# A change to a kernel

A Trainium2 kernel in raw Bass. Each change is traced through the code before it is run; then its result is given, and at the end why.

## The inputs

From the reference program:

~~~python
kernel_name = 'mk_adaln_ffn_d2_seqx_r2_a3fd0e'
~~~

The reference program's inputs, by name, type and shape:

~~~text
x: float32 [32, 128, 2048]
itok_B_3_7: int32 [32]
itok_B_0_7: int32 [32]
itok_B_2182_4065: int32 [32]
_lenS: int32 [32]
L0_cond_A: float32 [8, 2048, 16]
L0_cond_B: float32 [8, 16, 2048]
L0_ffn_up: float32 [16, 128, 512]
L0_ffn_down: float32 [16, 512, 128]
L0_ffn_perm: int32 [2048]
L1_cond_W_sess: float32 [8, 128, 256]
L1_cond_b_sess: float32 [8, 256]
L1_cond_W2: float32 [256, 128]
L1_cond_b2: float32 [128]
L1_ffn_qweight: int32 [2048, 1536]
L1_ffn_weight_scale: float32 [2048, 1]
L1_ffn_weight_zero_point: float32 [2048, 1]
L1_ffn_bias: float32 [2048]
~~~

## The kernel

This version passes the check below. Parts that the changes do not touch are left out, as marked.

~~~python
from contextlib import ExitStack
import numpy as np
import concourse.bass as bass
from concourse import mybir
# ... lines 5 to 10 stand in the diff
P = 128
B, C, D = 32, 128, 2048
NA, R = 8, 16
H, M = 16, 512
NS, HID = 8, 256
NK = D // P
GB = 4
GT = GB * C
NG = B // GB
HQ = 4
NQ = H // HQ
MT = M // P
KG = 7 * R
NIT = NQ * NG
# ... lines 25 to 30 stand in the diff
    if isinstance(i, int) and not 0 <= i2 < LAST:
        return None
# ... lines 33 to 44 stand in the diff
def build(nc, xT, adown, bdown, up, down, w_sess, b_sess, w2, b2, qw, dense, perm, perm_row,
          adapter, session, chan_len, time_len, ident, expand, rows, out):
    with ExitStack() as top:
        def sem(name):
            return top.enter_context(nc.semaphore(name))
        def sb(ctx, name, shape, dt):
            return ctx.enter_context(nc.sbuf_tensor(name, shape, dt))
# ... lines 52 to 58 stand in the diff
        rows_sb = sb(top, "rows_sb", [P, 2], F32)
        perm_sb = sb(top, "perm_sb", [P, NK], I32)
        shift = sb(top, "shift", [P, NK], I32)
        ysum = sb(top, "ysum", [P, STEPS], F32)
        dense_sb = sb(top, "dense_sb", [P, 3, NK], F32)
        nzero = sb(top, "nzero", [P, NK], F32)
        st01 = ExitStack()
        x_idx = sb(st01, "x_idx", [P, NIT, HQ], I32)
# ... lines 67 to 73 stand in the diff
        w2l = sb(st01, "w2l", [P, 2, P], F32R)
        dwt = sb(st01, "dwt", [P, HQ, 2, MT, P], F32R)
        gw = sb(st01, "gw", [P, HQ, NA, M], BF16)
        bxw = sb(st01, "bxw", [P, 2, GT], BF16)
        xt = sb(st01, "xt", [P, 2, HQ, GT], F32)
        psum = top.enter_context(nc.psum_tensor("psum", [P, 8, 512], F32))
        s_small = sem("small_loaded")
        s_tab = sem("tables_ready")
        s_up = sem("up_loaded")
# ... lines 83 to 95 stand in the diff
        s_bsp = sem("bx_split")
        s_bst = sem("bx_stored")
# ... lines 98 to 105 stand in the diff
        s_ph1 = sem("stage0_done")
        st0 = ExitStack()
        up_sb = sb(st0, "up_sb", [P, 2, M], F32)
# ... lines 109 to 130 stand in the diff
        cl_i = sb(st0, "cl_i", [P, B], I32)
        tl_i = sb(st0, "tl_i", [P, B], I32)
        pr_i = sb(st0, "pr_i", [P, D], I32)
        bs_sb = sb(st0, "bs_sb", [P, 2, NS], F32)
        seq = sb(st0, "seq", [P, NS, B], F32)
        pmod = sb(st0, "pmod", [P, NK], I32)
        st0.close()
        st1 = ExitStack()
        xch_ = sb(st1, "x1c_h", [P, 2, GB, HQ * P], F32R)
# ... lines 140 to 152 stand in the diff
        DN, TX, YP, TY = (psum[:, b, :] for b in range(4, 8))
# ... lines 154 to 160 stand in the diff
        s_idx = sem("step_idx_ready")
        s_u = sem("hidden_product")
        s_gl = sem("gelu_done")
        s_gs = sem("gelu_split")
        s_dn = sem("down_product")
        s_x1 = sem("x1_ready")
        s_tx = sem("x1_turned")
# ... lines 168 to 170 left out
        s_gl1 = sem("mixer_gelu")
        s_gh1 = sem("mixer_high")
        s_gs1 = sem("mixer_split")
        s_m2 = sem("y_product")
        s_yb = sem("y_bias_added")
# ... lines 176 to 182 stand in the diff
        yr = sb(st2, "yr", [P, 4, GT], F32)
        yh = sb(st2, "yh", [P, 4, GT], F32R)
        yl = sb(st2, "yl", [P, 4, GT], F32R)
        ones = sb(st2, "ones", [P, P], F32)
# ... lines 187 to 213 left out
        def wait_y_used(eng, g, half, k):
            hh = 2 * g + half
            if k >= 4:
                wait(eng, s_yu, hh * (NK - 1) + k - 3)
            elif not (isinstance(hh, int) and hh == 0):
                if k < 3:
                    eng.wait_ge(s_yu, (hh - 1) * (NK - 1) + k + NK - 3)
# ... lines 221 to 225 left out
        def _(sp):
            for dst, src in ((perm_sb, perm), (ad_i, adapter), (se_i, session), (cl_i, chan_len),
                             (tl_i, time_len), (rows_sb, rows), (ident_sb, ident),
                             (expand_sb, expand), (pr_i, perm_row), (b2_sb, b2)):
                sp.dma_start(dst[:], src[:]).then_inc(s_small, 16)
            sp.dma_start(bs_sb[:].rearrange("p a b -> p (a b)"), b_sess[:]).then_inc(s_small, 16)
            sp.dma_start(dense_sb[:].rearrange("p a b -> p (a b)"), dense[:]).then_inc(s_small, 16)
            sp.dma_start(w2raw[:].rearrange("p a b -> p (a b)"), w2[:]).then_inc(s_small, 16)
# ... lines 234 to 258 stand in the diff
            for q in range(NQ):
                for hq in range(HQ):
                    h = q * HQ + hq
# ... lines 262 to 287 stand in the diff
            def load_half(g, half):
                for k in range(NK):
                    n = k % 4
                    it = g + NG * (k // HQ)
                    it = it if isinstance(it, int) else sp.snap(it)
                    wait(sp, s_ysp, (2 * g + half) * NK + k - 3)
                    sp.dma_start(yr[:, n, :],
                                 y_dram[bass.ds(it, 1), :, k % HQ, :].rearrange("o p t -> (o p) t")).then_inc(s_yld[n], 16)
                    if 6 <= k < 14 and not (isinstance(g, int) and g == 0 and half == 0):
                        load_x1(g, half, k - 6)
            def load_x1(g, half, n):
                row = g * D + (half - 1) * 8 * P + n * P
                row = row if isinstance(row, int) else sp.snap(row)
                if n == 0 and isinstance(g, int):
                    sp.wait_ge(s_qf, NK)
                wait(sp, s_o, (2 * g + half - 1) * 8 + n - 3)
                sp.dma_start(x1r[:, n % 4, :], x1_dram[bass.ds(row, P), :]).then_inc(s_x1l[n % 4], 16)
# ... lines 305 to 311 left out
            for n in range(8):
                sp.wait_ge(s_os[n], 16 * NG * 2)
        @block.gpsimd
        def _(pool):
            pool.wait_ge(s_small, SMALL)
            for k in range(NK):
                nc.gpsimd.indirect_dma_start(
                    arow[:, k, :], None, adown[:],
                    bass.IndirectOffsetOnAxis(ap=perm_sb[:, k:k + 1], axis=0)).then_inc(s_apg, 16)
            pool.wait_ge(s_apg, 16 * NK)
            pool.wait_ge(s_tab, 1)
            def gather_x(it, par, n):
                nc.gpsimd.tensor_copy(sx_idx[:, par, :], x_idx[:, bass.ds(it, 1), :].rearrange("p o h -> p (o h)")).then_inc(s_idx, 1)
                pool.wait_ge(s_idx, n)
                pool.sem_inc(s_seen, 1)
                for hq in range(HQ):
                    nc.gpsimd.indirect_dma_start(
                        xt[:, par, hq, :], None, xT[:],
                        bass.IndirectOffsetOnAxis(ap=sx_idx[:, par, hq:hq + 1], axis=0)).then_inc(s_xld[par], 16)
            def gather_w(it, par, n):
                nc.gpsimd.tensor_copy(sw_idx[:, par, :], w_idx[:, bass.ds(it, 1), :].rearrange("p o h -> p (o h)")).then_inc(s_idx, 1)
                pool.wait_ge(s_idx, n)
                pool.sem_inc(s_seen, 1)
                for b in range(GB):
# ... lines 336 to 372 stand in the diff
            pool.wait_ge(s_ph2, 4)
            for k in range(NK):
                wait(pool, s_qf, k - 1)
                nc.gpsimd.indirect_dma_start(
                    qraw[:, k % 2, :], None, qw[:],
                    bass.IndirectOffsetOnAxis(ap=perm_sb[:, k:k + 1], axis=0)).then_inc(s_q[k % 2], 16)
            with pool.Fori(0, 2 * NG) as hh:
                for n in range(8):
                    row = pool.snap(hh * 8 * P + n * P)
                    pool.wait_ge(s_o, hh * 8 + n + 1)
                    pool.sem_inc(s_seen, 1)
                    pool.dma_start(out[bass.ds(row, P), :], dt_[:, n, :]).then_inc(s_os[n], 16)
# ... lines 385 to 416 stand in the diff
            chosen = [None] * GB
            def hidden(i, k, part):
                u = U[(k + part) % 2]
                for m in range(2):
                    for b in range(GB):
                        col = (2 * part + m) * P
                        g_tile = gw[0:KG, k % HQ, bass.ds(chosen[b], 1), col:col + P].rearrange("p o m -> p (o m)")
# ... lines 424 to 430 stand in the diff
                if now:
                    if k % HQ == 0:
                        for b in range(GB):
                            col = (2 * i + k // HQ) * GB + b
# ... lines 435 to 438 left out
                    wait(pe, s_gl, 2 * s)
                    hidden(i, k, 0)
                if tx:
                    j = UNROLL * tx[0] + tx[1]
                    pe.wait_ge(s_x1, j + 1)
                    wait(pe, s_xl, j)
                    for b in range(GB):
                        mm = nc.tensor.transpose(TX[:, b * C:(b + 1) * C],
                                                 xt[:, tx[1] // HQ, tx[1] % HQ, b * C:(b + 1) * C], ident_sb[:])
                    mm.then_inc(s_tx, 1)
                if now:
# ... lines 450 to 460 stand in the diff
                    for m in range(MT):
                        for w, a in ((0, ah), (1, ah), (0, al)):
                            mm = nc.tensor.matmul(DN, dwt[:, hq, w, m, :], a[:, dn[1] % 2, m // 2, m % 2, :],
                                                  start=(n == 0), stop=(n == 3 * MT - 1))
                            n += 1
                    mm.then_inc(s_dn, 1)
                if ty:
# ... lines 468 to 476 stand in the diff
                    if b == 0:
                        pe.wait_ge(s_wld[par], 16 * GB * (m1[0] + 1))
                        pe.wait_ge(s_xl, v + GB)
                    if now:
                        pe.wait_ge(s_gl, 2 * s + 1)
                    else:
                        pe.wait_ge(s_gl, 2 * STEPS)
                        pe.wait_ge(s_gl1, v - 1)
                    u = U[k % 2]
                    for x in range(2):
                        n = 0
                        for w, a in ((0, xch_), (1, xch_), (0, xcl_)):
                            mm = nc.tensor.matmul(u[:, x, :], ws[:, par, b, w, x * P:(x + 1) * P],
                                                  a[:, par, b, :], start=(n == 0), stop=(n == 2))
                            n += 1
                    mm.then_inc(s_m1, 1)
                if m2:
# ... lines 494 to 503 stand in the diff
            pe.sem_inc(s_m2, CREDIT)
            step_loop(pe, step, 8)
            pe.sem_inc(s_ph2, 1)
            pe.wait_ge(s_ph2, 4)
            for b in range(B):
                pe.wait_ge(s_sd, b + 2)
                bank = b // GB
                mm = nc.tensor.matmul(psum[:, bank, b % GB * C:(b % GB + 1) * C], ones[:], sdiag[:, b % 2, :],
                                      start=True, stop=True)
                mm.then_inc(s_sm, 1)
            def dense_group(g):
                for half in range(2):
                    for k in range(NK):
                        pe.wait_ge(s_qf, k + 1)
                        pe.wait_ge(s_ysp, g * 2 * NK + half * NK + k + 1)
                        for n in range(8):
                            if k == 0:
                                if half == 0 and isinstance(g, int):
                                    pe.wait_ge(s_se, n + 1)
                                else:
                                    pe.wait_ge(s_t, g * NK + half * 8 + n - 7)
# ... lines 525 to 527 left out
                            mm = nc.tensor.matmul(psum[:, n, :], q_sb[:, k, col:col + P], yl[:, k % 4, :],
                                                  start=False, stop=(k == NK - 1))
                            if k == NK - 1:
                                mm.then_inc(s_acc, 1)
                            elif n == 7:
                                mm.then_inc(s_yu, 1)
# ... lines 534 to 537 left out
        def _(act):
            act.wait_ge(s_wsp, 1)
            act.dma_start(ws_dram[0:NS * C, :].rearrange("(s c) h -> c s h", c=C),
                          wsp[:].rearrange("p s x h -> p s (x h)").bitcast(F32)).then_inc(s_wst, 16)
            act.dma_start(ws_dram[NS * C:NS * C + 1, :], zrow[:]).then_inc(s_wst, 16)
            def prepare(g):
# ... lines 544 to 573 stand in the diff
                s = UNROLL * i + k
                wait(act, s_dn, s - 1)
# ... lines 576 to 582 stand in the diff
                if now:
                    act.wait_ge(s_u, 2 * s + 1)
                    gelu(i, k, 0)
                if tx:
                    j = UNROLL * tx[0] + tx[1]
                    act.wait_ge(s_tx, j + 1)
                    if tx[1] % HQ == 0:
                        wait(act, s_m1, j - HQ)
                    dst = xch_[:, tx[1] // HQ, :, tx[1] % HQ * P:(tx[1] % HQ + 1) * P]
                    nc.scalar.activation(dst, TX.rearrange("p (b t) -> p b t", b=GB), ACT.Copy).then_inc(s_xh, 1)
                if now:
                    act.wait_ge(s_u, 2 * s + 2)
                    gelu(i, k, 1)
# ... lines 596 to 603 stand in the diff
                    wait(act, s_gs1, v)
                    b = UNROLL * (m1[0] % (NG // 2)) + m1[1]
                    for x in range(2):
                        a = nc.scalar.activation(raw[:, 2, x, :], U[k % 2][:, x, :], ACT.Gelu,
                                                 bias=bias_v[:, x, bass.ds(b, 1)])
                    a.then_inc(s_gl1, 1)
# ... lines 610 to 627 stand in the diff
                act.wait_ge(s_sm, GB * (bank + 1))
                nc.scalar.activation(sum_sb[:, bank, :], psum[:, bank, :], ACT.Copy).then_inc(s_se, 1)
            def unpack(k):
                act.wait_ge(s_qb, k + 1)
                nc.scalar.activation(q_sb[:, k, :], qraw[:, k % 2, :], ACT.Copy).then_inc(s_qf, 1)
            def y_high(g, half, k):
                act.wait_ge(s_yld[k % 4], 16 * (8 * g + 4 * half + k // 4 + 1))
                wait_y_used(act, g, half, k)
                nc.scalar.activation(yh[:, k % 4, :], yr[:, k % 4, :], ACT.Copy).then_inc(s_yh, 1)
# ... lines 637 to 659 left out
        def _(dve):
# ... lines 661 to 690 left out
            v.tensor_tensor(wsp[:, :, 1, :], wraw[:], wsp[:, :, 0, :].bitcast(F32), ALU.subtract).then_inc(s_wsp, 1)
# ... lines 692 to 701 left out
            v.tensor_copy(seq[:, 0, :], seq[:, 1, :]).then_inc(s_tab, 1)
            dve.wait_ge(s_tab, 1)
            dve.wait_ge(s_apg, 16 * NK)
            base = done
# ... lines 706 to 755 stand in the diff
                    wait(dve, s_ty, v3)
                    b = UNROLL * (ym_item[0] % (NG // 2)) + ym_item[1]
# ... lines 758 to 763 stand in the diff
                    low(k % 2, 0, s_gs)
                if tx:
                    j = UNROLL * tx[0] + tx[1]
                    dve.wait_ge(s_xh, j + 1)
                    cols = slice(tx[1] % HQ * P, (tx[1] % HQ + 1) * P)
                    par = tx[1] // HQ
                    v.tensor_tensor(xcl_[:, par, :, cols], TX.rearrange("p (b t) -> p b t", b=GB),
                                    xch_[:, par, :, cols].bitcast(F32), ALU.subtract).then_inc(s_xl, 1)
# ... lines 772 to 783 stand in the diff
            dve.sem_inc(s_ph2, 1)
            dve.wait_ge(s_ph2, 4)
            v.memset(ones[:], 1.0).then_inc(s_sd, 1)
            n_tot = 0
            ys = ysum[:].rearrange("p (q b) -> p q b", b=B)
            for a, b in ((ys[:, 0, :], ys[:, 1, :]), (ytot[:], ys[:, 2, :]), (ytot[:], ys[:, 3, :])):
                v.tensor_tensor(ytot[:], a, b, ALU.add).then_inc(s_tot, 1)
                n_tot += 1
                dve.wait_ge(s_tot, n_tot)
            for b in range(B):
                wait(dve, s_sm, b - 1)
                v.tensor_scalar(sdiag[:, b % 2, :], ident_sb[:], ytot[:, b:b + 1], None, ALU.mult).then_inc(s_sd, 1)
# ... lines 796 to 799 left out
            def y_low(g, half, k):
                dve.wait_ge(s_yh, (2 * g + half) * NK + k + 1)
                v.tensor_tensor(yl[:, k % 4, :], yr[:, k % 4, :], yh[:, k % 4, :].bitcast(F32),
                                ALU.subtract).then_inc(s_ysp, 1)
            def zero_point(g, half):
                last_g = g - 1 if half == 0 else g
                for n in range(8):
                    nn = 8 * (1 - half) + n
                    dve.wait_ge(s_acc, (2 * g + half - 1) * 8 + n + 1)
                    wait(dve, s_os[n], 16 * (2 * g + half - 1))
# ... lines 810 to 880 left out
~~~

## The check

Each version is built for the chip and then run in the instruction-level simulator with its race detector on. The run must end, and the outputs must be finite and agree with the reference within bounds. A version can fail by a data race, a semaphore race, a deadlock, NaN or inf, wrong values, a read of memory that it has not written, or a refusal by the build. The simulator fills memory that was never written with NaN and refuses most reads of bytes that still belong to an earlier tile. The race detector takes semaphore waits and drains, with what follows from them, as order. Queue order serves between TensorE's matmuls and transposes, except in the row-tile case below; on another engine it does not order a compute instruction's write after an earlier compute instruction's read, whatever the distance. It also counts as data races, when nothing orders them, two engines on one PSUM bank and 32-partition quadrant, reads included; two matmuls from different row tiles of one tiling mode into one bank and quadrant; and two Pool instructions in which different Q7 cores both read or both write the same 16 partitions, the cores being counted from each operand's start partition. A wait on an engine's compute instruction covers its earlier compute instructions. Most reads of SBUF or PSUM bytes last written under another tensor's name are refused, padding included.

## Change 1, to the kernel above

~~~diff
--- before.py
+++ after.py
@@ -5,6 +5,7 @@
 F32 = mybir.dt.float32
 F32R = mybir.dt.float32r
 BF16 = mybir.dt.bfloat16
+F16 = mybir.dt.float16
 I32 = mybir.dt.int32
 ALU = mybir.AluOpType
 ACT = mybir.ActivationFunctionType
@@ -25,6 +26,8 @@
 STEPS = NIT * HQ
 UNROLL = 8
 LAST = STEPS // UNROLL
+AHEAD = 2
+KC = NK // HQ
 CREDIT = 1
 def earlier(i, k, lag):
     i2, k2 = i + (k - lag) // UNROLL, (k - lag) % UNROLL
@@ -33,12 +36,15 @@
     return i2, k2
 def step_loop(engine, body, tail):
     for k in range(UNROLL):
-        body(0, k)
-    with engine.Fori(1, LAST) as i:
+        body(0, k, k // HQ + AHEAD)
+    with engine.Fori(1, (NG - AHEAD) // 2) as i:
         for k in range(UNROLL):
-            body(i, k)
+            body(i, k, 2 * i + (k // HQ + AHEAD))
+    with engine.Fori((NG - AHEAD) // 2, LAST) as i:
+        for k in range(UNROLL):
+            body(i, k, None)
     for k in range(tail):
-        body(LAST, k)
+        body(LAST, k, None)
 def wait(engine, sem, count):
     if not (isinstance(count, int) and count <= 0):
         engine.wait_ge(sem, count)
@@ -52,7 +58,6 @@
         g_dram = nc.dram_tensor("g_parts", [H, 3, R, NA, M], BF16).ap()
         bx_dram = nc.dram_tensor("bx_parts", [NG, P, GT], BF16).ap()
         ws_dram = nc.dram_tensor("ws_parts", [NS * C + 1, 2 * HID], F32).ap()
-        dw_dram = nc.dram_tensor("down_parts", [H, P, 2 * MT * P], F32).ap()
         y_dram = nc.dram_tensor("y_rows", [NIT, P, HQ, GT], F32).ap()
         x1_dram = nc.dram_tensor("x1_rows", [NG * D, GT], F32).ap()
         ident_sb = sb(top, "ident_sb", [P, P], F32)
@@ -67,7 +72,7 @@
         w_idx = sb(st01, "w_idx", [P, NIT, GB], I32)
         ad_v = sb(st01, "ad_v", [P, NIT, GB], I32)
         time_f = sb(st01, "time_f", [P, B], F32)
-        permrow_f = sb(st01, "permrow_f", [P, D], F32)
+        permrow_f = sb(st01, "permrow_f", [P, D], F16)
         bias_v = sb(st01, "bias_v", [P, 2, B], F32)
         b2_sb = sb(st01, "b2_sb", [P, 1], F32)
         w2h = sb(st01, "w2h", [P, 2, P], F32R)
@@ -83,13 +88,15 @@
         s_bld = sem("b_loaded")
         s_apg = sem("a_rows_loaded")
         s_acol = sem("a_tiles_picked")
-        s_xc = [sem(f"x_chunk_loaded{c}") for c in range(4)]
+        s_xc = [sem(f"x_chunk_loaded{c}") for c in range(2)]
         s_xcu = sem("x_chunk_used")
         s_draw = sem("down_loaded")
+        s_dpart = sem("down_part_made")
         s_gmm = sem("g_product")
         s_ghi = sem("g_high")
         s_gsp = sem("g_split")
         s_gst = sem("g_stored")
+        s_bxa = sem("bx_chunk_added")
         s_bxe = sem("bx_copied")
         s_sel = sem("select_ready")
         s_bxs = sem("bx_selected")
@@ -98,8 +105,6 @@
         s_wsp = sem("w_split")
         s_wst = sem("w_stored")
         s_dhi = sem("down_high")
-        s_dsp = sem("down_split")
-        s_dst = sem("down_stored")
         s_dv = sem("vector_step")
         s_bmid = sem("bx_middle")
         s_tot = sem("y_totals")
@@ -109,22 +114,13 @@
         arow = sb(st0, "arow", [P, NK, P], F32)
         acol = sb(st0, "acol", [P, 2, P], F32)
         zrow = sb(st0, "zrow", [1, 2 * HID], F32)
-        bcol = sb(st0, "bcol", [P, NK, P], F32)
-        xch = sb(st0, "xch", [P, 4, 4, GT], F32)
         gpart = sb(st0, "gpart", [P, 3, 2, M], BF16)
         grest = sb(st0, "grest", [P, 2, M], F32)
-        bx_sb = sb(st0, "bx_sb", [P, GT], F32)
-        bxp = sb(st0, "bxp", [P, 3, GT], BF16)
-        bxrest = sb(st0, "bxrest", [P, GT], F32)
-        sel = sb(st0, "sel", [P, GB, P], F32)
-        expand_sb = sb(st0, "expand_sb", [P, P], F32)
-        amask = sb(st0, "amask", [P, B], F32)
         cmask = sb(st0, "cmask", [P, B], F32)
         w_row = sb(st0, "w_row", [P, 2, B], F32)
         wraw = sb(st0, "wraw", [P, NS, HID], F32)
         wsp = sb(st0, "wsp", [P, NS, 2, HID], F32R)
-        draw = sb(st0, "draw", [P, 2, MT * P], F32)
-        dsp = sb(st0, "dsp", [P, 2, 2, MT * P], F32R)
+        draw0 = sb(st0, "draw0", [P, HQ, MT * P], F32)
         w2raw = sb(st0, "w2raw", [P, 2, P], F32)
         ad_i = sb(st0, "ad_i", [P, B], I32)
         se_i = sb(st0, "se_i", [P, B], I32)
@@ -140,13 +136,27 @@
         xcl_ = sb(st1, "x1c_l", [P, 2, GB, HQ * P], F32R)
         ws = sb(st1, "ws", [P, 2, GB, 2, HID], F32R)
         raw = sb(st1, "act_raw", [P, 3, 2, 512], F32)
-        ah = sb(st1, "act_h", [P, 2, 3, 2, 512], F32R)
-        al = sb(st1, "act_l", [P, 2, 3, 2, 512], F32R)
+        ah = sb(st1, "act_h", [P, 2, 2, 2, 512], F32R)
+        al = sb(st1, "act_l", [P, 2, 2, 2, 512], F32R)
+        mh = sb(st1, "mixer_h", [P, 2, 512], F32R)
+        ml = sb(st1, "mixer_l", [P, 2, 512], F32R)
         yb = sb(st1, "y_biased", [P, 512], F32)
         ym = sb(st1, "y_masked", [P, 512], F32)
-        yt = sb(st1, "y_turned", [P, 2, HQ, P], F32)
+        yt = sb(st1, "y_turned", [P, HQ, P], F32)
         sx_idx = sb(st1, "step_x_idx", [P, 2, HQ], I32)
         sw_idx = sb(st1, "step_w_idx", [P, 2, GB], I32)
+        stb = ExitStack()
+        bcol = sb(stb, "bcol", [P, NK, P], F32)
+        xch = sb(stb, "xch", [P, 2, KC // 2, GT], F32)
+        bx_sb = sb(stb, "bx_sb", [P, GT], F32)
+        bxp = sb(stb, "bxp", [P, 3, GT], BF16)
+        sel = sb(stb, "sel", [P, GB, P], F32)
+        expand_sb = sb(stb, "expand_sb", [P, P], F32)
+        amask = sb(stb, "amask", [P, B], F32)
+        stb.close()
+        stc = ExitStack()
+        draw = sb(stc, "draw", [P, HQ, MT * P], F32)
+        stc.close()
         st1.close()
         st01.close()
         U = [psum[:, 0:2, :], psum[:, 2:4, :]]
@@ -154,7 +164,7 @@
         s_gld = [sem(f"g_loaded{n}") for n in range(HQ)]
         s_bld1 = [sem(f"bx_loaded{n}") for n in range(2)]
         s_wld = [sem(f"w_loaded{n}") for n in range(2)]
-        s_dld = [sem(f"down_parts_loaded{n}") for n in range(HQ)]
+        s_dld = sem("down_parts_ready")
         s_xld = [sem(f"x_rows_loaded{n}") for n in range(2)]
         s_x1st = [sem(f"x1_rows_stored{n}") for n in range(2)]
         s_seen = sem("pool_waited")
@@ -176,7 +186,7 @@
         s_ym = sem("y_mask_applied")
         s_ty = sem("y_turned_product")
         s_ye = sem("y_turned_copied")
-        s_yst = [sem(f"y_stored{n}") for n in range(2)]
+        s_yst = sem("y_stored")
         st2 = ExitStack()
         q_sb = sb(st2, "q_sb", [P, NK, D], F32R)
         sum_sb = sb(st2, "sum_sb", [P, NG, GT], F32)
@@ -234,25 +244,33 @@
             sp.dma_start(wraw[:], w_sess[:].rearrange("(s c) h -> c s h", c=C)).then_inc(s_small, 16)
             sp.dma_start(bcol[:], bdown.rearrange("(k p) r -> p k r", p=P)).then_inc(s_bld, 16)
             def load_chunk(g, c):
-                src = xT[bass.ds(g * D + c * 4 * P, 4 * P), :].rearrange("(k p) t -> p k t", p=P)
-                sp.dma_start(xch[:, c, :, :], src).then_inc(s_xc[c], 16)
-            def load_weights(g):
+                for h in range(2):
+                    row = g * D + (c * KC + h * (KC // 2)) * P
+                    row = row if isinstance(row, int) else sp.snap(row)
+                    wait(sp, s_xcu, 2 * (HQ * g + c) + h - 1)
+                    sp.dma_start(xch[:, h, :, :],
+                                 xT[bass.ds(row, KC // 2 * P), :].rearrange("(k p) t -> p k t", p=P)).then_inc(s_xc[h], 16)
+            def load_up(g):
+                g = g if isinstance(g, int) else sp.snap(g)
+                wait(sp, s_gmm, g)
                 sp.dma_start(up_sb[:].rearrange("p h m -> p (h m)"),
                              up[:, bass.ds(g * 2 * M, 2 * M)]).then_inc(s_up, 16)
-                sp.dma_start(draw[:].rearrange("p a m -> p (a m)"),
-                             down[:, bass.ds(g * 2 * MT * P, 2 * MT * P)]).then_inc(s_draw, 16)
-            load_weights(0)
-            for c in range(4):
+            def load_down(q, dst):
+                sp.dma_start(dst[:].rearrange("p a m -> p (a m)"),
+                             down[:, q * HQ * MT * P:(q + 1) * HQ * MT * P]).then_inc(s_draw, 16)
+            load_up(0)
+            load_chunk(0, 0)
+            load_down(0, draw0)
+            for c in range(1, HQ):
                 load_chunk(0, c)
-            with sp.Fori(1, NG) as g:
-                sp.wait_ge(s_gmm, g)
-                sp.wait_ge(s_dsp, g)
-                load_weights(g)
-                for c in range(4):
-                    sp.wait_ge(s_xcu, 4 * g - 3 + c)
-                    load_chunk(g, c)
-            def load_bx(g, par, free):
+            load_up(1)
+            for c in range(HQ):
+                load_chunk(1, c)
+            with sp.Fori(2, H // 2) as g:
+                load_up(g)
+            def load_bx(g, par, free, stored):
                 g = g if isinstance(g, int) else sp.snap(g)
+                wait(sp, s_bst, stored)
                 wait(sp, s_u, free)
                 sp.dma_start(bxw[:, par, :],
                              bx_dram[bass.ds(g, 1), :, :].rearrange("o p m -> (o p) m")).then_inc(s_bld1[par], 16)
@@ -262,26 +280,31 @@
                     wait(sp, s_u, 2 * (STEPS // NQ * q - HQ + 1 + hq) if q else 0)
                     if h % 2 == 0:
                         sp.wait_ge(s_gst, 48 * (h // 2 + 1))
-                        sp.wait_ge(s_dst, 16 * (h // 2 + 1))
                     for rep in range(4):
                         parts, lo, n = ((0, 2), 2 * R * rep, 2 * R) if rep < 3 else ((2, 3), 6 * R, R)
                         sp.dma_start(gw[lo:lo + n, hq, :, :].rearrange("p a m -> p (a m)"),
                                      g_dram[h, parts[0]:parts[1], :, :, :].rearrange("x r a m -> (x r) (a m)")).then_inc(s_gld[hq], 16)
-                    wait(sp, s_dn, (STEPS // NQ * q - HQ + 1 + hq) if q else 0)
-                    sp.dma_start(dwt[:, hq, :, :, :].rearrange("p x m d -> p (x m d)").bitcast(F32),
-                                 dw_dram[h, :, :]).then_inc(s_dld[hq], 16)
                 def iteration(j, par):
                     it = NG * q + 2 * j + par
                     if not (isinstance(j, int) and it == NIT - 1):
-                        load_bx((2 * j + par + 1) % NG, 1 - par, 2 * HQ * it)
+                        last = isinstance(j, int) and j == NG // 2 - 1 and par == 1
+                        load_bx((2 * j + par + 1) % NG, 1 - par, 2 * HQ * it, 0 if q or last else 64 * (it + 2))
+                    if q == 0 and not (isinstance(j, int) and j == NG // 2 - 1):
+                        for c in range(HQ):
+                            load_chunk(it + AHEAD, c)
                 if q == 0:
-                    sp.wait_ge(s_bst, 64 * NG)
-                    load_bx(0, 0, 0)
+                    load_bx(0, 0, 0, 64)
                 iteration(0, 0)
                 iteration(0, 1)
                 with sp.Fori(1, NG // 2 - 1) as j:
                     iteration(j, 0)
                     iteration(j, 1)
+                if q + 1 < NQ:
+                    if q == 0:
+                        sp.wait_ge(s_bst, 64 * NG)
+                    else:
+                        sp.wait_ge(s_dld, HQ * (q + 1))
+                    load_down(q + 1, draw)
                 iteration(NG // 2 - 1, 0)
                 iteration(NG // 2 - 1, 1)
             sp.wait_ge(s_ph2, 4)
@@ -336,37 +359,56 @@
                     nc.gpsimd.indirect_dma_start(
                         ws[:, par, b, :, :].rearrange("p x h -> p (x h)").bitcast(F32), None, ws_dram[:],
                         bass.IndirectOffsetOnAxis(ap=sw_idx[:, par, b:b + 1], axis=0)).then_inc(s_wld[par], 16)
-            def scatter_x1(it, par):
-                for hq in range(HQ):
-                    pool.wait_ge(s_x1, HQ * it + hq + 1)
-                    pool.sem_inc(s_seen, 1)
-                    nc.gpsimd.indirect_dma_start(
-                        x1_dram[:], bass.IndirectOffsetOnAxis(ap=sx_idx[:, par, hq:hq + 1], axis=0),
-                        xt[:, par, hq, :], None).then_inc(s_x1st[par], 16)
+            def scatter_x1(it, par, hq):
+                pool.wait_ge(s_x1, HQ * it + hq + 1)
+                pool.sem_inc(s_seen, 1)
+                nc.gpsimd.indirect_dma_start(
+                    x1_dram[:], bass.IndirectOffsetOnAxis(ap=sx_idx[:, par, hq:hq + 1], axis=0),
+                    xt[:, par, hq, :], None).then_inc(s_x1st[par], 16)
             pool.sem_inc(s_ph1, 1)
             gather_x(0, 0, 1)
             gather_x(1, 1, 2)
             enter_stage1(pool)
             pool.wait_ge(s_wst, 32)
             gather_w(0, 0, 3)
-            def iteration(it, par, first):
-                scatter_x1(it, par)
+            def down_parts(q, hq):
+                pool.wait_ge(s_draw, 16 * (q + 1))
+                nc.gpsimd.tensor_copy(dwt[:, hq, 0, :, :].rearrange("p m d -> p (m d)"), draw[:, hq, :]).then_inc(s_dpart, 1)
+                pool.wait_ge(s_dpart, (q - 1) * HQ + hq + 1)
+                nc.gpsimd.tensor_tensor(dwt[:, hq, 1, :, :].rearrange("p m d -> p (m d)"), draw[:, hq, :],
+                                        dwt[:, hq, 0, :, :].rearrange("p m d -> p (m d)").bitcast(F32),
+                                        ALU.subtract).then_inc(s_dld, 1)
+            def iteration(it, par, quad):
+                for hq in range(HQ):
+                    scatter_x1(it, par, hq)
+                    if quad is not None and quad + 1 < NQ:
+                        down_parts(quad + 1, hq)
                 if not (isinstance(it, int) and it >= NIT - 2):
                     pool.wait_ge(s_tx, HQ * (it + 1))
-                    pool.wait_ge(s_x1st[par], 16 * HQ * (first + 1))
+                    pool.wait_ge(s_x1st[par], 16 * HQ * ((it - par) // 2 + 1))
                     pool.sem_inc(s_seen, 1)
                     gather_x(it + 2, par, 2 * it + 4)
                 if not (isinstance(it, int) and it == NIT - 1):
                     wait(pool, s_m1, HQ * it)
                     pool.sem_inc(s_seen, 1)
                     gather_w(it + 1, 1 - par, 2 * it + 5 if not (isinstance(it, int) and it >= NIT - 2) else 2 * NIT)
-            iteration(0, 0, 0)
-            iteration(1, 1, 0)
-            with pool.Fori(1, NIT // 2 - 1) as j:
-                iteration(2 * j, 0, j)
-                iteration(2 * j + 1, 1, j)
-            iteration(NIT - 2, 0, 0)
-            iteration(NIT - 1, 1, 0)
+            def store_bx(g):
+                pool.wait_ge(s_bsp, g + 1)
+                pool.sem_inc(s_seen, 1)
+                for lo, part in ((0, 0), (32, 1), (64, 2), (96, 0)):
+                    pool.dma_start(bx_dram[bass.ds(g, 1), lo:lo + 32, :].rearrange("o p t -> (o p) t"),
+                                   bxp[lo:lo + 32, part, :]).then_inc(s_bst, 16)
+            for q in range(NQ):
+                def pair(j):
+                    for par in range(2):
+                        it = NG * q + 2 * j + par
+                        iteration(it, par, q if isinstance(j, int) and j == NG // 2 - 1 and par == 1 else None)
+                        if q == 0 and not (isinstance(j, int) and j == NG // 2 - 1):
+                            store_bx(it + AHEAD)
+                pair(0)
+                with pool.Fori(1, NG // 2 - 1) as j:
+                    pair(j)
+                pair(NG // 2 - 1)
             for par in range(2):
                 pool.wait_ge(s_x1st[par], 16 * HQ * NIT // 2)
             pool.sem_inc(s_ph2, 1)
@@ -385,32 +427,40 @@
         @block.tensor
         def _(pe):
             pe.wait_ge(s_bld, 16)
-            def adapter_rows(g):
+            def weights(g):
                 pe.wait_ge(s_up, 16 * g + 16)
                 pe.wait_ge(s_acol, g + 1)
                 wait(pe, s_gsp, g)
                 for n in range(2):
                     mm = nc.tensor.matmul(psum[:, n, :], acol[:, n, :], up_sb[:, n, :], start=True, stop=True)
                 mm.then_inc(s_gmm, 1)
-                wait(pe, s_bxe, g)
-                for k in range(NK):
-                    if k % 4 == 0:
-                        pe.wait_ge(s_xc[k // 4], 16 * g + 16)
-                    mm = nc.tensor.matmul(psum[:, 2, :], bcol[:, k, :], xch[:, k // 4, k % 4, :],
-                                          start=(k == 0), stop=(k == NK - 1))
-                    if k % 4 == 3:
+            def bx_chunk(g, c):
+                n = HQ * g + c
+                wait(pe, s_bxa, n)
+                for k in range(KC):
+                    h = k // (KC // 2)
+                    if k % (KC // 2) == 0:
+                        pe.wait_ge(s_xc[h], 16 * (n + 1))
+                    mm = nc.tensor.matmul(TY, bcol[:, c * KC + k, :], xch[:, h, k % (KC // 2), :],
+                                          start=(k == 0), stop=(k == KC - 1))
+                    if k % (KC // 2) == KC // 2 - 1:
                         mm.then_inc(s_xcu, 1)
-                pe.wait_ge(s_bxe, g + 1)
+            def bx_select(g):
+                pe.wait_ge(s_bxa, HQ * (g + 1))
                 pe.wait_ge(s_sel, g + 1)
-                wait(pe, s_bsp, g)
                 for b in range(GB):
-                    mm = nc.tensor.matmul(psum[:, 3, b * C:(b + 1) * C], sel[:, b, :],
+                    mm = nc.tensor.matmul(YP[:, b * C:(b + 1) * C], sel[:, b, :],
                                           bx_sb[:, b * C:(b + 1) * C], start=True, stop=True)
                 mm.then_inc(s_bxs, 1)
-            adapter_rows(0)
-            with pe.Fori(1, NG) as g:
-                adapter_rows(g)
-            pe.wait_ge(s_bsp, NG)
+            for g in range(AHEAD):
+                weights(g)
+                for c in range(HQ):
+                    bx_chunk(g, c)
+                bx_select(g)
+                pe.wait_ge(s_bxe, g + 1)
+            with pe.Fori(AHEAD, H // 2) as g:
+                weights(g)
+            pe.wait_ge(s_gsp, H // 2)
             pe.sem_inc(s_ph1, 1)
             enter_stage1(pe)
             adapters = ad_v[0:1, :, :].rearrange("p i b -> p (i b)")
@@ -424,7 +474,7 @@
                         mm = nc.tensor.matmul(u[:, m, b * C:(b + 1) * C], g_tile,
                                               bxw[0:KG, k // HQ, b * C:(b + 1) * C], start=True, stop=True)
                 mm.then_inc(s_u, 1)
-            def step(i, k):
+            def step(i, k, group):
                 s = UNROLL * i + k
                 now, dn, tx = earlier(i, k, 0), earlier(i, k, 1), earlier(i, k, 2)
                 m1, m2, ty = earlier(i, k, 6), earlier(i, k, 7), earlier(i, k, 8)
@@ -450,11 +500,15 @@
                     if earlier(i, k, 7):
                         pe.wait_ge(s_gl1, s - 6)
                     hidden(i, k, 1)
+                if group is not None:
+                    if ty:
+                        wait(pe, s_ye, UNROLL * ty[0] + ty[1] + CREDIT)
+                    bx_chunk(group, k % HQ)
                 if dn:
                     j = UNROLL * dn[0] + dn[1]
                     par, hq = dn[1] // HQ, dn[1] % HQ
                     if par == 0:
-                        pe.wait_ge(s_dld[hq], 16 * (dn[0] // (NG // 2) + 1))
+                        pe.wait_ge(s_dld, dn[0] // (NG // 2) * HQ + (hq + 1))
                     pe.wait_ge(s_gs, 2 * j + 2)
                     wait(pe, s_x1, j)
                     n = 0
@@ -468,9 +522,15 @@
                     v = UNROLL * ty[0] + ty[1]
                     pe.wait_ge(s_ym, v + 1)
                     wait(pe, s_ye, v + CREDIT)
+                    if group is not None:
+                        pe.wait_ge(s_bxa, HQ * group + k % HQ + 1)
                     for t in range(HQ):
                         mm = nc.tensor.transpose(TY[:, t * P:(t + 1) * P], ym[:, t * P:(t + 1) * P], ident_sb[:])
                     mm.then_inc(s_ty, 1)
+                if group is not None and k % HQ == HQ - 1:
+                    if m2:
+                        wait(pe, s_yb, UNROLL * m2[0] + m2[1])
+                    bx_select(group)
                 if m1:
                     v = UNROLL * m1[0] + m1[1]
                     par, b = m1[1] // GB, m1[1] % GB
@@ -494,10 +554,12 @@
                     v = UNROLL * m2[0] + m2[1]
                     pe.wait_ge(s_gs1, v + 1)
                     wait(pe, s_yb, v)
+                    if group is not None and k % HQ == HQ - 1:
+                        pe.wait_ge(s_bxe, group + 1)
                     n = 0
                     for x in range(2):
-                        for w, a in ((w2h, ah), (w2l, ah), (w2h, al)):
-                            mm = nc.tensor.matmul(YP, w[:, x, :], a[:, m2[1] % 2, 2, x, :],
+                        for w, a in ((w2h, mh), (w2l, mh), (w2h, ml)):
+                            mm = nc.tensor.matmul(YP, w[:, x, :], a[:, x, :],
                                                   start=(n == 0), stop=(n == 5))
                             n += 1
                     mm.then_inc(s_m2, 1)
@@ -544,30 +606,27 @@
                 act.wait_ge(s_gmm, g + 1)
                 wait(act, s_gst, 48 * g)
                 nc.scalar.activation(gpart[:, 0, :, :], psum[:, 0:2, :], ACT.Copy).then_inc(s_ghi, 1)
-                act.wait_ge(s_draw, 16 * g + 16)
-                wait(act, s_dst, 16 * g)
-                nc.scalar.activation(dsp[:, :, 0, :], draw[:], ACT.Copy).then_inc(s_dhi, 1)
                 act.wait_ge(s_gsp, g + 1)
                 for part in range(3):
                     act.dma_start(g_dram[bass.ds(2 * g, 2), part, :, :, :].rearrange("h r a m -> (r a) h m"),
                                   gpart[:, part, :, :]).then_inc(s_gst, 16)
-                act.wait_ge(s_dsp, g + 1)
-                act.dma_start(dw_dram[bass.ds(2 * g, 2), :, :].rearrange("h p x -> p h x"),
-                              dsp[:].rearrange("p h x m -> p h (x m)").bitcast(F32)).then_inc(s_dst, 16)
-                act.wait_ge(s_xcu, 4 * g + 4)
-                wait(act, s_bxs, g)
-                nc.scalar.activation(bx_sb[:], psum[:, 2, :], ACT.Copy).then_inc(s_bxe, 1)
+            def bx_copy(g):
+                act.wait_ge(s_bxs, g + 1)
+                nc.scalar.activation(bx_sb[:], YP, ACT.Copy).then_inc(s_bxe, 1)
+            for g in range(AHEAD):
+                prepare(g)
+                if g == 0:
+                    act.wait_ge(s_draw, 16)
+                    nc.scalar.activation(dwt[:, :, 0, :, :].rearrange("p h m d -> p h (m d)"), draw0[:],
+                                         ACT.Copy).then_inc(s_dhi, 1)
+                bx_copy(g)
                 act.wait_ge(s_bsp, g + 1)
                 for lo, part in ((0, 0), (32, 1), (64, 2), (96, 0)):
-                    act.dma_start(bx_dram[bass.ds(g, 1), lo:lo + 32, :].rearrange("o p t -> (o p) t"),
-                                  bxp[lo:lo + 32, part, :]).then_inc(s_bst, 16)
-            prepare(0)
-            with act.Fori(1, NG) as g:
+                    act.dma_start(bx_dram[g, lo:lo + 32, :], bxp[lo:lo + 32, part, :]).then_inc(s_bst, 16)
+            with act.Fori(AHEAD, H // 2) as g:
                 prepare(g)
             act.wait_ge(s_wst, 32)
-            act.wait_ge(s_gst, 48 * NG)
-            act.wait_ge(s_bst, 64 * NG)
-            act.wait_ge(s_dst, 16 * NG)
+            act.wait_ge(s_gst, 48 * (H // 2))
             act.sem_inc(s_ph1, 1)
             enter_stage1(act)
             def gelu(i, k, part):
@@ -576,7 +635,7 @@
                 nc.scalar.activation(ah[:, k % 2, part, :, :], U[(k + part) % 2], ACT.Gelu)
                 wait(act, s_gs, 2 * s - 1 + part)
                 nc.scalar.activation(raw[:, part, :, :], U[(k + part) % 2], ACT.Gelu).then_inc(s_gl, 1)
-            def step(i, k):
+            def step(i, k, group):
                 s = UNROLL * i + k
                 now, tx = earlier(i, k, 0), earlier(i, k, 2)
                 m1, m2, ty = earlier(i, k, 6), earlier(i, k, 7), earlier(i, k, 8)
@@ -596,8 +655,10 @@
                 if ty:
                     v = UNROLL * ty[0] + ty[1]
                     act.wait_ge(s_ty, v + 1)
-                    wait(act, s_yst[k % 2], 8 * (v - ty[1] % 2) + CREDIT)
-                    nc.scalar.activation(yt[:, k % 2, :, :].rearrange("p a b -> p (a b)"), TY, ACT.Copy).then_inc(s_ye, 1)
+                    wait(act, s_yst, 16 * v + CREDIT)
+                    nc.scalar.activation(yt[:].rearrange("p a b -> p (a b)"), TY, ACT.Copy).then_inc(s_ye, 1)
+                if group is not None and k % HQ == HQ - 1:
+                    bx_copy(group)
                 if m1:
                     v = UNROLL * m1[0] + m1[1]
                     act.wait_ge(s_m1, v + 1)
@@ -610,18 +671,16 @@
                 if ty:
                     act.wait_ge(s_ye, UNROLL * ty[0] + ty[1] + 1 + CREDIT)
                     y_dst = y_dram[bass.ds(2 * ty[0] + ty[1] // GB, 1), :, :, ty[1] % GB * C:(ty[1] % GB + 1) * C]
-                    act.dma_start(y_dst.rearrange("o p k t -> (o p) k t"), yt[:, k % 2, :, :]).then_inc(s_yst[k % 2], 16)
+                    act.dma_start(y_dst.rearrange("o p k t -> (o p) k t"), yt[:]).then_inc(s_yst, 16)
                 if m2:
                     v = UNROLL * m2[0] + m2[1]
                     act.wait_ge(s_m2, v + 1 + CREDIT)
                     wait(act, s_ym, v)
                     nc.scalar.activation(yb[:], YP, ACT.Identity, bias=b2_sb[:, 0:1]).then_inc(s_yb, 1)
             act.sem_inc(s_ye, CREDIT)
-            for n in range(2):
-                act.sem_inc(s_yst[n], CREDIT)
+            act.sem_inc(s_yst, CREDIT)
             step_loop(act, step, 8)
-            for n in range(2):
-                act.wait_ge(s_yst[n], 8 * STEPS + CREDIT)
+            act.wait_ge(s_yst, 16 * STEPS + CREDIT)
             act.sem_inc(s_ph2, 1)
             act.wait_ge(s_ph2, 4)
             for bank in range(NG):
@@ -706,50 +765,61 @@
             def prepare(g):
                 wait(dve, s_gmm, g)
                 v.tensor_copy(acol[:], arow[:, bass.ds(2 * g, 2), :]).then_inc(s_acol, 1)
-                wait(dve, s_bxs, g)
-                for b in range(GB):
-                    a = v.tensor_scalar(sel[:, b, :], expand_sb[:], amask[:, bass.ds(g * GB + b, 1)], None, ALU.mult)
-                a.then_inc(s_sel, 1)
                 dve.wait_ge(s_ghi, g + 1)
                 v.tensor_tensor(grest[:], psum[:, 0:2, :], gpart[:, 0, :, :], ALU.subtract).then_inc(s_dv, 1)
-                dve.wait_ge(s_dv, 4 * g + (base + 1))
+                dve.wait_ge(s_dv, 2 * g + (base + 1))
                 v.tensor_copy(gpart[:, 1, :, :], grest[:]).then_inc(s_dv, 1)
-                dve.wait_ge(s_dv, 4 * g + (base + 2))
+                dve.wait_ge(s_dv, 2 * g + (base + 2))
                 v.tensor_tensor(gpart[:, 2, :, :], grest[:], gpart[:, 1, :, :], ALU.subtract).then_inc(s_gsp, 1)
                 dve.wait_ge(s_gsp, g + 1)
-                dve.wait_ge(s_dhi, g + 1)
-                v.tensor_tensor(dsp[:, :, 1, :], draw[:], dsp[:, :, 0, :].bitcast(F32), ALU.subtract).then_inc(s_dsp, 1)
-                dve.wait_ge(s_bxs, g + 1)
+            def bx_add(g, c):
+                n = HQ * g + c
+                if c == 0:
+                    wait(dve, s_bxs, g)
+                    for b in range(GB):
+                        a = v.tensor_scalar(sel[:, b, :], expand_sb[:], amask[:, bass.ds(g * GB + b, 1)], None, ALU.mult)
+                    a.then_inc(s_sel, 1)
+                    wait(dve, s_bsp, g)
+                    dve.wait_ge(s_xcu, 2 * n + 2)
+                    v.tensor_copy(bx_sb[:], TY).then_inc(s_bxa, 1)
+                else:
+                    dve.wait_ge(s_bxa, n)
+                    dve.wait_ge(s_xcu, 2 * n + 2)
+                    v.tensor_tensor(bx_sb[:], bx_sb[:], TY, ALU.add).then_inc(s_bxa, 1)
+            def bx_parts(g):
+                dve.wait_ge(s_bxe, g + 1)
                 wait(dve, s_bst, 64 * g)
-                v.tensor_copy(bxp[:, 0, :], psum[:, 3, :]).then_inc(s_dv, 1)
-                dve.wait_ge(s_dv, 4 * g + (base + 3))
-                v.tensor_tensor(bxrest[:], psum[:, 3, :], bxp[:, 0, :], ALU.subtract).then_inc(s_dv, 1)
-                dve.wait_ge(s_dv, 4 * g + (base + 4))
-                v.tensor_copy(bxp[:, 1, :], bxrest[:]).then_inc(s_bmid, 1)
-                dve.wait_ge(s_bmid, g + 1)
-                v.tensor_tensor(bxp[:, 2, :], bxrest[:], bxp[:, 1, :], ALU.subtract).then_inc(s_bsp, 1)
-                dve.wait_ge(s_bsp, g + 1)
-            prepare(0)
-            with dve.Fori(1, NG) as g:
+                v.tensor_copy(bxp[:, 0, :], bx_sb[:]).then_inc(s_bmid, 1)
+                dve.wait_ge(s_bmid, 3 * g + 1)
+                v.tensor_tensor(bx_sb[:], bx_sb[:], bxp[:, 0, :], ALU.subtract).then_inc(s_bmid, 1)
+                dve.wait_ge(s_bmid, 3 * g + 2)
+                v.tensor_copy(bxp[:, 1, :], bx_sb[:]).then_inc(s_bmid, 1)
+                dve.wait_ge(s_bmid, 3 * g + 3)
+                v.tensor_tensor(bxp[:, 2, :], bx_sb[:], bxp[:, 1, :], ALU.subtract).then_inc(s_bsp, 1)
+            for g in range(AHEAD):
+                prepare(g)
+                for c in range(HQ):
+                    bx_add(g, c)
+                    if g == 0 and c == 0:
+                        dve.wait_ge(s_dhi, 1)
+                        v.tensor_tensor(dwt[:, :, 1, :, :].rearrange("p h m d -> p h (m d)"), draw0[:],
+                                        dwt[:, :, 0, :, :].rearrange("p h m d -> p h (m d)").bitcast(F32),
+                                        ALU.subtract).then_inc(s_dld, 1)
+                        dve.sem_inc(s_dld, HQ - 1)
+                bx_parts(g)
+            with dve.Fori(AHEAD, H // 2) as g:
                 prepare(g)
             dve.wait_ge(s_wsp, 1)
-            dve.wait_ge(s_dsp, NG)
+            dve.wait_ge(s_dld, HQ)
             dve.sem_inc(s_ph1, 1)
             enter_stage1(dve)
             def low(par, slot, done_sem):
                 v.tensor_tensor(al[:, par, slot, :, :], raw[:, slot, :, :],
                                 ah[:, par, slot, :, :].bitcast(F32), ALU.subtract).then_inc(done_sem, 1)
-            def step(i, k):
+            def step(i, k, group):
                 s = UNROLL * i + k
                 now, dn, tx = earlier(i, k, 0), earlier(i, k, 1), earlier(i, k, 2)
                 m2, ym_item = earlier(i, k, 7), earlier(i, k, 8)
-                if m2:
-                    v2 = UNROLL * m2[0] + m2[1]
-                    dve.wait_ge(s_gl1, v2 + 1)
-                    wait(dve, s_m2, v2 - 1 + CREDIT)
-                    v.tensor_copy(ah[:, m2[1] % 2, 2, :, :], raw[:, 2, :, :]).then_inc(s_gh1, 1)
-                    dve.wait_ge(s_gh1, v2 + 1)
-                    low(m2[1] % 2, 2, s_gs1)
                 if ym_item:
                     v3 = UNROLL * ym_item[0] + ym_item[1]
                     dve.wait_ge(s_yb, v3 + 1)
@@ -758,6 +828,13 @@
                     v.scalar_tensor_tensor(ym[:], permrow_f[:, bass.ds(ym_item[0] // (NG // 2) * HQ * P, HQ * P)],
                                            time_f[:, bass.ds(b, 1)], yb[:], ALU.is_lt, ALU.mult,
                                            accum_out=ysum[:, bass.ds(v3, 1)]).then_inc(s_ym, 1)
+                if m2:
+                    v2 = UNROLL * m2[0] + m2[1]
+                    dve.wait_ge(s_gl1, v2 + 1)
+                    wait(dve, s_m2, v2 + CREDIT)
+                    v.tensor_copy(mh[:], raw[:, 2, :, :]).then_inc(s_gh1, 1)
+                    dve.wait_ge(s_gh1, v2 + 1)
+                    v.tensor_tensor(ml[:], raw[:, 2, :, :], mh[:].bitcast(F32), ALU.subtract).then_inc(s_gs1, 1)
                 if now:
                     dve.wait_ge(s_gl, 2 * s + 1)
                     wait(dve, s_dn, s - 1)
@@ -772,12 +849,16 @@
                 if now:
                     dve.wait_ge(s_gl, 2 * s + 2)
                     low(k % 2, 1, s_gs)
+                if group is not None:
+                    bx_add(group, k % HQ)
                 if dn:
                     j = UNROLL * dn[0] + dn[1]
                     par, hq = dn[1] // HQ, dn[1] % HQ
                     dve.wait_ge(s_dn, j + 1)
                     dve.wait_ge(s_xld[par], 16 * HQ * (dn[0] + 1))
                     v.tensor_tensor(xt[:, par, hq, :], xt[:, par, hq, :], DN, ALU.add).then_inc(s_x1, 1)
+                if group is not None and k % HQ == HQ - 1:
+                    bx_parts(group)
             step_loop(dve, step, 8)
             for watched, count in ((s_x1, STEPS), (s_ym, STEPS), (s_xl, STEPS), (s_gs1, STEPS)):
                 dve.wait_ge(watched, count)
~~~

### Trace

1. The diff, hunk by hunk.
- Constants: `F16`, `AHEAD = 2`, `KC = NK // HQ` = 4. `step_loop` passes a third argument: groups 2,3 at i=0, then `Fori(1, 3)` gives 4..7, then None.
- DRAM: `dw_dram` goes. `permrow_f` becomes F16.
- Semaphores: `s_xc` shrinks to two; `s_dpart` and `s_bxa` are new; `s_dsp` and `s_dst` go; `s_dld` and `s_yst` become single.
- SBUF: st0 loses bcol, xch, bx buffers, `draw`, `dsp`, and gains `draw0`. st1 gains `mh`, `ml`; `ah`, `al`, `yt` shrink. `stb` holds the bx buffers above st1; `stc` puts `draw` at the start of `stb`.
- SP: half-chunk loads, `load_up`, `load_down`, `load_bx` with a `stored` count, chunk loads inside `iteration`.
- Pool: `down_parts`, `store_bx`, `pair`.
- PE: `weights`, `bx_chunk` into TY (bank 7), `bx_select` into YP (bank 6), both also inside `step`.
- ACT: `bx_copy`, one yt buffer, stage-0 high part of dwt.
- DVE: `bx_add`, `bx_parts`, the mixer split into `mh`/`ml`, mask step moved up.

2. Space, in bytes per partition. Top: 512+8+64+64+512+192+64 = 1,416. st01: 3×512+128+4,096+256+4+2×1,024+16,384+32,768+2,048+16,384 = 75,652. st1: 3×16,384+12,288+2×16,384+2×4,096+3×2,048+64 = 108,608. stb: 8,192+8,192+2,048+3,072+2,048+512+128 = 24,192. The sum is 209,868. The Trainium skill's SBUF page leaves about 208 KiB = 212,992 after the scratch, so roughly 3 KB remain. Fits.

3. Does st0 reach into `stb`, which is live beside it in stage 0? st0: up_sb 4K, arow 8K, acol 1K, zrow 2K, gpart 6K, grest 4K, wraw 8K, wsp 16K, draw0 8K, w2raw 1K, pr_i 8K, seq 1K and about 1K of small ones, near 68 KiB. st1 is 106 KiB, so `stb` lies above. `draw` is 4·512·4 = 8,192 bytes, exactly over `bcol`. Its first load follows `sp.wait_ge(s_bst, 64 * NG)`, which comes after the last group's `bx_select`, hence after PE's last read of `bcol`. Closed.

4. Stage 0, g=0. SP loads up, chunk (0,0), `draw0`, then chunks 1..3; half h of chunk n waits `s_xcu` ≥ 2n+h-1, exactly the increment that retired chunk n-1's half h. PE's `bx_chunk` waits `s_bxa` ≥ n before rewriting TY, and DVE reads TY after `s_xcu` ≥ 2n+2. `bx_select` waits `s_bxa` 4; ACT's `bx_copy` waits `s_bxs`; DVE's `bx_parts` waits `s_bxe`. `s_dv` now rises by 2 per group, matching `2 * g + (base + 1)` and `+ 2`. ACT stores groups 0 and 1, so `s_bst` ends stage 0 at 2·4·16 = 128. No race or stall.

5. `dve.sem_inc(s_dld, HQ - 1)` follows an instruction that increments `s_dld` by one. Could the three arrive before the subtract finishes and let PE through at hq=0? `dve.wait_ge(s_dld, HQ)` needs all four before DVE raises `s_ph1`, and `s_dld` reaches 4 only with the subtract complete. If `enter_stage1`, whose body is left out, waits on all of `s_ph1`, PE is covered.

6. `permrow_f` in F16: row indices below 2048 are exact there, and `time_f` remains F32. Its writer is in the lines left out.

7. Stage 1, first trip on SP, q=0. `load_bx(0, 0, 0, 64)` passes. `iteration(0, 0)`: it=0, `load_bx(1, ...)` has stored 64·2 = 128, which passes; then `load_chunk(2, c)` for four chunks. These feed PE steps 0..3, whose group is 0+2 = 2. `s_xc[h]` stands at 16·12 after chunk n=11.

8. `iteration(0, 1)`: it=1, stored = 64·3 = 192, so `wait(sp, s_bst, stored)` waits for group 2 to be in DRAM. Only after that call does SP issue `load_chunk(it + AHEAD, c)`, which is group 3. Who brings `s_bst` from 128 to 192? Only the Pool's `store_bx(2)`, since ACT stores just `range(AHEAD)`. In `pair(0)` it comes after `iteration(0, 0, None)`.

9. Pool's `iteration(0)` runs `scatter_x1(0, 0, hq)` for hq = 0..3, and the last waits `s_x1` ≥ 4. It then waits `s_tx` ≥ 4. `s_x1` = 4 is DVE's add for item j=3, in its `dn` branch: `earlier(i, k, 1)` makes that step 4. That add waits `s_dn` ≥ 4, which PE raises in its own `dn` branch at step 4. `s_tx` ≥ 4 comes even later, at step 5 (lag 2).

10. PE at step 4: i=0, k=4, group = 4 // 4 + 2 = 3. The order in `step` is hidden part 0, tx (j=2), hidden part 1, then `bx_chunk(group, k % HQ)`, then `dn`. `bx_chunk(3, 0)` has n = 12 and waits `s_xc[0]` ≥ 16·13 = 208. SP has raised it to 192, as step 7 shows. PE therefore stands before `dn` for j=3.

11. Can another path break this? Group 3 is loaded nowhere else: stage 0 loads chunks of groups 0 and 1, and `sp.Fori(2, H // 2)` calls only `load_up`. DVE cannot make `s_x1` 4 either: its step 4 also runs `bx_add(3, 0)` before its `dn` branch, waiting `s_xcu` ≥ 26, while PE has made 24. Pool cannot reach `store_bx(2)` sooner, although `s_bsp` = 3 is available from step 3. The cycle: PE waits on SP's chunk; SP waits on `s_bst` 192; Pool waits on `s_x1` 4; DVE waits on PE's `bx_chunk` and `s_dn` 4; PE is the first party again. No timing enters it.

12. Remaining places, briefly. Steps 0..3 before the stall: TY and YP have no y traffic, since m2 and ty have lags 7 and 8, so no bank conflict precedes it. `down_parts` reads and writes whole tiles from partition 0, so each Q7 core keeps its own partitions, and its subtract waits `s_dpart`. `load_down` for q≥1 waits `s_dld` HQ·(q+1), so `draw` has been read. The later single-buffered `mh`/`ml` wait `s_m2` ≥ v2+CREDIT, and yt waits `s_yst`; neither is reached.

13. Ranking: no build refusal or earlier race appears in the printed lines; the operands are legal and the space fits. The wait cycle at PE step 4, with SP at `s_bst` 192, is met on every schedule. The forecast is a hang.

Verdict before the run: it deadlocks (chance of passing: 4 in 100).

### Result

The version deadlocked.

~~~text
DeadlockException: Deadlock detected!
simulate(): machine quiescent with 22 timeline(s) still parked — deadlock:
  Core 0: PL waits for DVE, DVE waits for PE, PE waits for SP, SP waits for PL.
  The program has branches, so an instruction said to be still to come may never run.
  Core 0: PL is stuck at I-1171 (EventSemaphore, just before kernel.py:365): x1_ready (Sem147) is 3 and must be >= 4. DVE I-10864 (TensorTensor, kernel.py:859) would add 1, but comes 2 instructions after I-10861, where DVE is stuck; 20 more instructions would add to it.
  Core 0: DVE is stuck at I-10861 (TensorCopy, kernel.py:784): x_chunk_used (Sem108) is 24 and must be >= 26. PE I-3823 (Matmult, kernel.py:444) would add 1, but comes 1 instruction after I-3822, where PE is stuck; 23 more instructions would add to it.
  Core 0: PE is stuck at I-3822 (Matmult, kernel.py:444): x_chunk_loaded0 (Sem106) is 192 and must be >= 208. SP I-158 (DMACopy, kernel.py:251) would add 16, but comes 2 instructions after I-155, where SP is stuck; 11 more instruction
~~~

## Trying a fix

Steps 8 to 11 found this cycle: PL at x1_ready 3 of 4, DVE at x_chunk_used 24 of 26, PE at x_chunk_loaded0 192 of 208. The message is cut before SP's line. SP must issue a group's chunks before its `s_bst` wait.

~~~diff
--- before.py
+++ after.py
@@ -287,10 +287,10 @@
                 def iteration(j, par):
                     it = NG * q + 2 * j + par
+                    if q == 0 and not (isinstance(j, int) and j == NG // 2 - 1):
+                        for c in range(HQ):
+                            load_chunk(it + AHEAD, c)
                     if not (isinstance(j, int) and it == NIT - 1):
                         last = isinstance(j, int) and j == NG // 2 - 1 and par == 1
                         load_bx((2 * j + par + 1) % NG, 1 - par, 2 * HQ * it, 0 if q or last else 64 * (it + 2))
-                    if q == 0 and not (isinstance(j, int) and j == NG // 2 - 1):
-                        for c in range(HQ):
-                            load_chunk(it + AHEAD, c)
                 if q == 0:
                     load_bx(0, 0, 0, 64)
~~~

For iteration `it`, the chunk loads wait at most for PE step 4·it+2. The following `load_bx` waits for a Pool store that needs nothing past step 4·it+1, and its data serves step 4·it+4, so the cycle opens. No count or space total changes. The risk is a fault the hang hid: TY and YP sharing after step 7, or the Pool's `dwt` parts. Their printed waits line up, so a pass is likelier than not. Chance of passing: 77 in 100.

The patched version stopped with an error in the simulator.

~~~text
RuntimeError: Attempt to update semaphore #120 bx_stored in software dma but it must start at 0 and instead its value is 128
~~~

### A second try, on top of the first

The first fault is gone: the run now passes PE step 4 and reaches the Pool's first `store_bx`, where a fault that the hang hid shows. Semaphore 120, `s_bst`, holds 128 at its first software DMA. In stage 0 ACT makes 2 groups · 4 DMAs · 16 = 128 on it; change 1 then hands the later stores to the Pool, whose `pool.dma_start(...).then_inc(s_bst, 16)` needs a semaphore that starts at 0. One repair is to have one kind of issuer for `s_bst`. Moving stage 0's two stores to the Pool keeps every count in SP's and DVE's waits, where a second semaphore would split them. The Pool's other DMA semaphores printed, `s_xld`, `s_wld`, `s_x1st`, `s_q`, `s_os` and `s_apg`, show no such mix.

~~~diff
--- before.py
+++ after.py
@@ -366,4 +366,12 @@
                     x1_dram[:], bass.IndirectOffsetOnAxis(ap=sx_idx[:, par, hq:hq + 1], axis=0),
                     xt[:, par, hq, :], None).then_inc(s_x1st[par], 16)
+            def store_bx(g):
+                pool.wait_ge(s_bsp, g + 1)
+                pool.sem_inc(s_seen, 1)
+                for lo, part in ((0, 0), (32, 1), (64, 2), (96, 0)):
+                    pool.dma_start(bx_dram[bass.ds(g, 1), lo:lo + 32, :].rearrange("o p t -> (o p) t"),
+                                   bxp[lo:lo + 32, part, :]).then_inc(s_bst, 16)
+            for g in range(AHEAD):
+                store_bx(g)
             pool.sem_inc(s_ph1, 1)
             gather_x(0, 0, 1)
@@ -393,10 +401,4 @@
                     pool.sem_inc(s_seen, 1)
                     gather_w(it + 1, 1 - par, 2 * it + 5 if not (isinstance(it, int) and it >= NIT - 2) else 2 * NIT)
-            def store_bx(g):
-                pool.wait_ge(s_bsp, g + 1)
-                pool.sem_inc(s_seen, 1)
-                for lo, part in ((0, 0), (32, 1), (64, 2), (96, 0)):
-                    pool.dma_start(bx_dram[bass.ds(g, 1), lo:lo + 32, :].rearrange("o p t -> (o p) t"),
-                                   bxp[lo:lo + 32, part, :]).then_inc(s_bst, 16)
             for q in range(NQ):
                 def pair(j):
@@ -621,7 +623,4 @@
                                          ACT.Copy).then_inc(s_dhi, 1)
                 bx_copy(g)
-                act.wait_ge(s_bsp, g + 1)
-                for lo, part in ((0, 0), (32, 1), (64, 2), (96, 0)):
-                    act.dma_start(bx_dram[g, lo:lo + 32, :], bxp[lo:lo + 32, part, :]).then_inc(s_bst, 16)
             with act.Fori(AHEAD, H // 2) as g:
                 prepare(g)
~~~

`s_bst` is now raised by the Pool alone, from 0, and still reads 128 after groups 0 and 1, so all its waits keep their counts. In stage 0 the Pool waits only for `s_bsp` 1 and 2, and DVE's second `bx_parts` waits for the first store, so no cycle forms. `bxp` is overwritten only after `s_bst`. Later steps, quad changes and `down_parts` are still unrun, which keeps the doubt sizeable. Chance of passing: 70 in 100.

The patched version passed the check.

The pass confirms both repairs together; neither was tested alone in a passing run, and the patched version was not run on a chip. The patch cures both faults. It gives up some freedom: in iterations 0 to 5, SP issues the `bx` load behind that iteration's four `load_chunk` calls, which wait on `s_xcu`, and Pool reaches `s_ph1` only after `s_bsp` is 2. The in-loop `bx` work of the change stays. The second try names only the waits of the moved stores: before them the Pool's stage 0 also waits for `s_small`, `s_apg` and `s_tab`, none of which depends on those stores.

## Why change 1 failed

A queue blocked on a wait issues nothing behind it; the code of `iteration(j, par)` decides the first fault. Before the change SP loaded all chunks in stage 0 and waited for `s_bst` ≥ `64 * NG` once, after the last chunk load, so no load stood behind a store that depended on it. Not run on a chip, but the semaphore waits are the same there, so the kernel would hang.

The second fault has another rule: by the message, a semaphore that a software DMA updates must start at 0. The Trainium skill's DMA page asks that a DMA semaphore be dedicated and be 0 at its first DMA use. The simulator refused the Pool's software DMA because ACT's stores had already raised `s_bst` to 128. Before the change ACT issued every `bx` store, so `s_bst` had one kind of issuer; dividing the stores between ACT and Pool broke that.

The trace in hindsight. Steps 8 to 11 decided the hang, and they hold: for SP the printed message says that it waits for Pool and breaks off before a count, so its 192 comes from the code. The space terms of step 2 sum to 209,868. The second fault was in view and was not named: step 4 has ACT bring `s_bst` to 128, and step 8 has Pool carry it on to 192, but neither asks whether a software DMA may take over a semaphore that is not 0. Steps 5 and 6 rest partly on left-out lines (`enter_stage1`, the writer of `permrow_f`); the patched version keeps those parts and passed, so they caused no failure.

To carry over. When loads move from a prologue into a pipelined loop on one queue, check each wait placed before a load: trace whether the increment it needs depends, through the other engines, on that very load. Check also that a semaphore is still 0 at its first software DMA, whatever else may raise it, above all when stores move to another engine.
